# A change to a kernel

A Trainium2 kernel in raw Bass. Each change is traced through the code before it is run; then its result is given, and at the end why.

## The inputs

The reference program's inputs, by name, type and shape:

~~~text
x: float32 [16, 128, 256]
ctx_2048: float32 [16, 128, 256]
L0_xattn_Wq: float32 [512, 256]
L0_xattn_Wk: float32 [256, 64]
L0_xattn_Wv: float32 [256, 64]
L0_xattn_Wsk: float32 [256, 64]
L0_xattn_Wsv: float32 [256, 64]
L0_xattn_Wo: float32 [256, 256]
L0_ffn_w1: float32 [1024, 256]
L0_ffn_w2: float32 [256, 1024]
~~~

## The kernel

This version passes the check below. Parts that the changes do not touch are left out, as marked.

~~~python
from contextlib import ExitStack
import concourse.bass as bass
from concourse import mybir
F32 = mybir.dt.float32
BF16 = mybir.dt.bfloat16
U16 = mybir.dt.uint16
ALU = mybir.AluOpType
ACT = mybir.ActivationFunctionType
AX = mybir.AxisListType
P = 128
HID = 256
H = 32
HK = 8
G = H // HK
D = HID // H
BLK = 32
NI = P // BLK
W_SSM = 64
W_ATT = 32
WIN_S = W_SSM + BLK
WIN_A = W_ATT + BLK
WIN = WIN_S + WIN_A
NB = 16
NPAIR = NB // 2
DFF = 1024
LN_EPS = 1e-5
Q_EPS = 1e-5
MAGIC = 1.5 * 2.0 ** 23
WINDOW = ((W_SSM, WIN_S + BLK), (BLK, WIN), (0, WIN), (0, WIN))
Q_PART = (0, 0, 1, 0, 2, 1)
K_PART = (0, 1, 0, 2, 0, 1)
NCOMB = len(Q_PART)
DATA_ROWS = NCOMB * D
MASK_ROW = 64
SCORE_ROWS = 96
DH = D * HK
MAX_ROW = 96
ALL_ROWS = 99
CONST_ROWS = ALL_ROWS - DATA_ROWS
def score_constants():
    import numpy as np
    def bits(a):
        u = np.ascontiguousarray(a, dtype=np.float32).view(np.uint32).astype(np.uint64)
        return ((u + 0x7FFF + ((u >> 16) & 1)) >> 16).astype(np.uint16)
    def value(b):
        return (b.astype(np.uint32) << 16).view(np.float32)
    def parts(a):
        a = np.asarray(a, np.float32)
        out = []
        for _ in range(3):
            b = bits(a)
            out.append(b)
            a = a - value(b)
        return out
# ... lines 55 to 69 left out
    at = MASK_ROW - DATA_ROWS
# ... lines 71 to 78 left out
def xattn_ffn(nc, x_d, ctx_d, wq_d, wk_d, wv_d, wsk_d, wsv_d, wo_d, w1_d, w2_d, qc_d, kc_d, id_d, out_d, v_d):
    with ExitStack() as stack:
        def sb(name, shape, dt=F32):
            return stack.enter_context(nc.sbuf_tensor(name, shape, dt))
        def sem(name):
            return stack.enter_context(nc.semaphore(name))
        def sem2(name):
            return [sem(f"{name}_{i}") for i in range(2)]
# ... lines 87 to 90 left out
        ident = sb("ident", [P, P])
        ident_b = sb("ident_b", [P, P], BF16)
# ... lines 93 to 121 left out
        stats2 = sb("stats2", [P, 6])
        stats_x1 = sb("stats_x1", [P, NB, 6])
        x1_now = sb("x1_now", [P, HID])
        mv1 = sb("mv1", [P, NB, 2])
        mv2 = sb("mv2", [P, NB, 2])
        rstd1 = sb("rstd1", [P, NB])
        nmr1 = sb("nmr1", [P, NB])
        rstd2 = sb("rstd2", [P, NB])
        small = sb("small", [P, 24])
        rows_of = sb("rows_of", [P, 3, 2])
        neg_half = sb("neg_half", [P, NB])
        w1_t = sb("w1_t", [P, 2, DFF], BF16)
        w2_t = sb("w2_t", [P, 8, HID], BF16)
        ffn_s = sb("ffn_s", [P, 5, NB])
        psum = stack.enter_context(nc.psum_tensor("psum", [P, 8, 512], F32))
        bank_s = [psum[:, 0, :], psum[:, 1, :]]
        bank_t = [psum[:, 2, :], psum[:, 3, :]]
        bank_pv = psum[:, 4, :]
        bank_tr = psum[:, 5, :]
        bank_q = psum[:, 6, :]
        bank_k = psum[:, 7, :]
        bank_tr_b = bank_tr.bitcast(BF16)
        pr0 = probs[:, 0].rearrange("p a b -> p (a b)")
        pr1 = probs[:, 1].rearrange("p a b -> p (a b)")
        w1_raw = pr0[:, 0:2048]
        w2_raw = pr0[:, 2048:4096]
        w1_q = pr1[:, 0:1024].bitcast(BF16).rearrange("p (a d) -> p a d", a=8)
        w2_q = pr1[:, 1024:2048].bitcast(BF16).rearrange("p (a f) -> p a f", a=2)
        junk = pr1[:, 2048:4096]
        xn2 = act_t
        xq = xn[:].rearrange("p b d -> p (b d)").bitcast(BF16).rearrange("p (n d) -> p n d", n=4)
        xq_t = wq_both[:].rearrange("p a k d -> p (a k d)").bitcast(BF16).rearrange("p (n k t) -> p n k t", n=NB, k=2)
        q1 = q_aug[:, 1].rearrange("p a b c d -> p (a b c d)")
        k1 = k_aug[:, 1].rearrange("p a b c d -> p (a b c d)")
        h_act = q1[:, 0:4096].bitcast(F32).rearrange("p (s f) -> p s f", s=2)
        h_rnd = q1[:, 4096:8192].bitcast(F32).rearrange("p (s f) -> p s f", s=2)
        h_q = k1[:, 0:2048].rearrange("p (s f) -> p s f", s=2)
        h_t = k1[:, 2048:4096].rearrange("p (s f t) -> p s f t", s=2, f=8)
        y_out = k1[:, 4096:5120].bitcast(F32).rearrange("p (s d) -> p s d", s=2)
        x_first, x_rest, id_in, tab_in, wq_in, wkv_in, wo_in = (sem(n) for n in (
            "x_first", "x_rest", "id_in", "tab_in", "wq_in", "wkv_in", "wo_in"))
        tab2_in, w12_in = sem("tab2_in"), sem("w12_in")
        ctx_in_s, qk_moved, v_stored, v_staged, m_moved = map(sem2, ("ctx_loaded", "qk_moved", "v_stored", "v_staged", "m_moved"))
        (wq_ready, wk_ready, ident_ready, const_ready, v_zero, ln1_stats, ln1_rstd, xn_ready,
         act_t_done, act_t_out, q_proj, q_high, q_rest_s, q_parts, k_proj, k_high, k_rest_s, k_parts,
         v_proj, v_out, v_ready, s_done, s_max, nm_step, nm_ready, nm_t_done, nm_t_out, st_done, exp_done,
         pv_done, den_ready, o_ready, wo_done, x1_ready, ln2_stats, ln2_agg, q_mid, k_mid, bn_step, bn2_step, k_low, turn_done, quotient, x1_kept, ln1_factor, ones_ready, rows_step) = (sem(n) for n in (
             "wq_ready", "wk_ready", "ident_ready", "const_ready", "v_zero", "ln1_stats", "ln1_rstd", "xn_ready",
             "act_t_done", "act_t_out", "q_proj", "q_high", "q_rest_s", "q_parts", "k_proj", "k_high", "k_rest_s",
             "k_parts", "v_proj", "v_out", "v_ready", "s_done", "s_max", "nm_step", "nm_ready", "nm_t_done", "nm_t_out",
             "st_done", "exp_done", "pv_done", "den_ready", "o_ready", "wo_done", "x1_ready", "ln2_stats", "ln2_agg", "q_mid", "k_mid",
             "bn_step", "bn2_step", "k_low", "turn_done", "quotient", "x1_kept", "ln1_factor", "ones_ready", "rows_step"))
        (w_sq, w_sum, w_ms, w_rms, w_scale, w1_step, w2_step, w1_quant, w2_quant, w_trans, w_trans_out, ln2_step, ln2_factor,
         xn2_ready, xq_step, xq_scale, xn2_round, xq_ready, xq_trans, xq_t_out,
         h_done, h_gelu, h_max, h_floor, h_scale, h_round, h_quant, h_undo, h_trans, h_t_act, h_t_dve, y_mm, y_ready) = (
             sem(n) for n in (
                 "w_sq", "w_sum", "w_ms", "w_rms", "w_scale", "w1_step", "w2_step", "w1_quant", "w2_quant", "w_trans",
                 "w_trans_out", "ln2_step", "ln2_factor", "xn2_ready", "xq_step", "xq_scale", "xn2_round", "xq_ready",
                 "xq_trans", "xq_t_out", "h_done", "h_gelu", "h_max", "h_floor", "h_scale", "h_round", "h_quant",
                 "h_undo", "h_trans", "h_t_act", "h_t_dve", "y_mm", "y_ready"))
        y_stored = sem2("y_stored")
        T_STEPS = {4: (0,), 5: (1, 2), 6: (3, 4), 7: (5, 6), 8: (7,)}
        WEIGHT_STEPS = {4: 0, 5: 1, 6: 2, 7: 3}
        START = 1
        def wait(eng, s, value):
            if not isinstance(value, int) or value > 0:
                eng.wait_ge(s, value)
        def token_tile(buf, n):
            if isinstance(n, int):
                return buf[:, n, :]
            return buf[:, bass.ds(n, 1), :].rearrange("p o f -> p (o f)")
        def column(buf, n):
            if isinstance(n, int):
                return buf[:, n:n + 1]
            return buf[:, bass.ds(n, 1)]
        def active(it, p, u):
            J = 2 * it + p
            if not isinstance(J, int):
                return True, True, True, True
            s = 2 * J - 3 + u
            return J < NPAIR, 0 <= s < NB, 0 <= s - 1 < NB, 0 <= s - 2 < NB
        def run(eng, body, first=2, last=4):
            for it in range(first):
                body(it, 0)
                body(it, 1)
            with eng.Fori(first, last) as it:
                body(it, 0)
                body(it, 1)
            for J in range(2 * last, NPAIR + 3):
                body(J // 2, J % 2)
        def run_ffn(step, extra, eng):
            for i in range(8):
                if i:
                    step(i // 2, i % 2)
                extra(i)
            with eng.Fori(4, NB // 2) as it:
                step(it, 0)
                step(it, 1)
            for i in range(NB, NB + 3):
                step(i // 2, i % 2)
        def tile_of(it, p, lag):
            n = 2 * it + p - lag
            if isinstance(n, int) and not 0 <= n < NB:
                return None
            return n, (p + lag) % 2, it + (p - lag) // 2
        def q_out(gl, c):
            return bank_q[DH * gl:DH * gl + DH, 2 * P * c:2 * P * c + 2 * P].rearrange("p (n q) -> p n q", q=BLK)
        def key_windows(rows, first, blocks, width):
            a = rows[:, :, first:first + width]
            return bass.AP(tensor=a.tensor, offset=a.offset, ap=[a.ap[0], a.ap[1], [BLK, blocks], [1, width]])
        block = stack.enter_context(nc.Block())
        @block.sync
        def _(sp):
# ... lines 235 to 241 left out
            V_ROW = 2 * HK * D
            def v_rows(par, src, dims):
                a = v_d[par, src]
                return bass.AP(tensor=a.tensor, offset=a.offset, ap=dims)
            def tables(par, done):
                for b in range(2):
                    sp.dma_start(q_aug[DATA_ROWS:ALL_ROWS, par, :, b].rearrange("p h i q -> p h (i q)").bitcast(U16),
                                 qc_d).then_inc(done, 16)
                sp.dma_start(k_aug[DATA_ROWS:ALL_ROWS, par].rearrange("p h b i w -> p (h b) (i w)").bitcast(U16),
                             kc_d.unsqueeze(1).to_broadcast([CONST_ROWS, 2 * HK, NI * WIN])).then_inc(done, 16)
            tables(0, tab_in)
            def body(it, p):
                J = 2 * it + p
# ... lines 255 to 297 left out
            with sp.Fori(0, NB // 2) as it:
                for p in range(2):
                    n = 2 * it + p
                    sp.wait_ge(y_ready, n + 1)
                    sp.dma_start(out_d[bass.ds(n, 1)].rearrange("o t d -> (o t) d"), y_out[:, p, :]).then_inc(y_stored[p], 16)
            for p in range(2):
                sp.wait_ge(y_stored[p], 16 * (START + NB // 2))
        @block.tensor
        def _(pe):
            def transposes(b, it, p, J):
                wait(pe, xn_ready, 2 * J + b + 1)
                wait(pe, ctx_in_s[p], 16 * (it + 1))
                wait(pe, act_t_out, 2 * J + b)
                wait(pe, nm_t_out, 2 * J - 3)
                for c in range(4):
                    src = ctx_in[:, p, b, :] if c < 2 else xn[:, b, :]
                    mm = pe.transpose(bank_tr[:, c * P:(c + 1) * P], src[:, (c % 2) * P:(c % 2 + 1) * P], ident[:])
                mm.then_inc(act_t_done, 1)
            def project_q(piece, J):
                c, half = piece // 2, piece % 2
                if piece == 0:
                    wait(pe, act_t_out, 2 * J + 2)
                    wait(pe, q_rest_s, J)
                for k in range(2 * half, 2 * half + 2):
                    mm = pe.matmul(bank_q[:, 256 * c:256 * c + 256], wq[:, k, c, :], act_t[:, k, :],
                                   start=(k == 0), stop=(k == 3))
                if piece == 3:
                    mm.then_inc(q_proj, 1)
            def project_k(J):
                wait(pe, v_out, J)
                for k in range(2):
                    for src in range(2):
                        mm = pe.matmul(bank_k[DH * src:DH * src + DH, 0:256], wk[:, 2 * src + k, :], act_t[:, 2 * src + k, :],
                                       start=(k == 0), stop=(k == 1))
                mm.then_inc(k_proj, 1)
            def project_v(J):
                wait(pe, k_rest_s, J + 1)
                for src in range(2):
                    for b in range(2):
                        at = 128 * src + 64 * b
                        for k in range(2):
                            mm = pe.matmul(bank_k[:, at:at + 64], act_t[:, 2 * src + k, b * P:(b + 1) * P],
                                           wkv_raw[:, 2 * src + k, 1, :], start=(k == 0), stop=(k == 1))
                mm.then_inc(v_proj, 1)
# ... lines 342 to 353 left out
            def maxima(s, J):
                wait(pe, nm_ready, s + 1)
                wait(pe, act_t_out, min(2 * J + 2, NB) if isinstance(J, int) else 2 * J + 2)
                wait(pe, nm_t_out, s)
                for i in range(NI):
                    src = nm_split[:, i + (i > 1), :, :].rearrange("p a h -> p (a h)")
                    mm = pe.transpose(bank_tr_b[0:3 * HK, P * i:P * i + P], src, ident_b[:])
                mm.then_inc(nm_t_done, 1)
            def scores_t(grp, t, par, u):
# ... lines 363 to 366 left out
                def q_of(hk, i):
                    return q_aug[rows, par, hk, u, i, :]
                def main(hk, i, at):
                    return pe.matmul(out[:, at:at + P], k_aug[rows, par, hk, u, i, BLK:WIN], q_of(hk, i),
                                     start=True, stop=True)
# ... lines 372 to 375 left out
                else:
# ... lines 377 to 382 left out
                    for quad in range(4):
                        hk, i = head_a + quad % 2, 2 + quad // 2
                        mm = pe.matmul(out[32 * quad:32 * quad + 32, 3 * P:4 * P], k_aug[rows, par, hk, u, i, 0:BLK],
                                       q_of(hk, i), start=True, stop=True, tile_position=(0, 32 * quad))
                    mm.then_inc(st_done, 1)
            PIECES = [(0, 0, 1, 0), (0, 1, 2, 0), (0, 2, 3, 0), (0, 3, 1, 1), (1, 0, 2, 1), (1, 1, 3, 1),
                      (1, 2, 0, 2), (1, 3, 2, 3), (1, 3, 3, 4)]
            def values(n, par_v, b, t, J, u):
                if n == 0:
                    wait(pe, exp_done, 8 * t + 8)
                    wait(pe, v_ready, J - 2 + u)
                    wait(pe, x1_ready, START + t)
                grp, col, i, kind = PIECES[n]
                for c in range(4):
# ... lines 397 to 404 left out
                if n == len(PIECES) - 1:
                    mm.then_inc(pv_done, 1)
            def project_out(t, J):
                pe.wait_ge(wo_in, 256)
                wait(pe, o_ready, START + t + 1)
                for c in range(2):
                    mm = pe.matmul(bank_pv[:, 0:HID], o_t[:, c, :], wo[:, c, :], start=(c == 0), stop=(c == 1))
                mm.then_inc(wo_done, 1)
            def body(it, p):
                J = 2 * it + p
                for u in range(2):
# ... lines 416 to 421 left out
                    for k in range(12):
# ... lines 423 to 451 left out
                        if at == (1, 0) and k == 3:
                            pe.wait_ge(w_sq, 2)
                            pe.matmul(bank_pv[:, 0:2], ones[:], small[:, 0:2], start=True, stop=True).then_inc(w_sum, 1)
                        if at == (1, 1) and k in WEIGHT_STEPS:
                            transpose_weights(WEIGHT_STEPS[k])
                        if at == (2, 0) and k == 3:
                            pe.wait_ge(w_trans_out, 4)
                    if has_s:
                        maxima(s, J)
            def transpose_weights(m):
                pe.wait_ge(w2_quant if m < 2 else w1_quant, 1)
                wait(pe, w_trans_out, max(m - 2, 0))
                dst = psum[:, 2 + m % 3, :].bitcast(BF16)
                for a in range(8):
                    src = w2_q[:, m, P * a:P * a + P] if m < 2 else w1_q[:, a, P * (m - 2):P * (m - 2) + P]
                    mm = pe.transpose(dst[:, P * a:P * a + P], src, ident_b[:])
                mm.then_inc(w_trans, 1)
            def transpose_xq(g):
                pe.wait_ge(xq_ready, g + 1)
                pe.wait_ge(v_out, NPAIR)
                wait(pe, xq_t_out, g)
                dst = bank_k.bitcast(BF16)
                for a in range(8):
                    mm = pe.transpose(dst[:, P * a:P * a + P], xq[:, a // 2, P * (a % 2):P * (a % 2) + P], ident_b[:])
                mm.then_inc(xq_trans, 1)
            pe.wait_ge(id_in, 16)
            pe.wait_ge(ident_ready, 1)
            pe.wait_ge(wq_ready, 1)
            pe.wait_ge(wk_ready, 1)
            def body_guarded(it, p):
                J = 2 * it + p
                if isinstance(J, int) and J == 1:
                    pe.wait_ge(tab_in, 48)
                    pe.wait_ge(v_zero, 1)
                if isinstance(J, int) and J == 1:
                    pe.wait_ge(tab2_in, 48)
                body(it, p)
            def up(n, slot):
                if isinstance(n, int) and n == 0:
                    pe.wait_ge(s_max, 8 * NB)
                if isinstance(n, int) and n == 1:
                    pe.wait_ge(exp_done, 8 * NB)
                wait(pe, h_gelu, n - 1)
                wait(pe, xq_t_out, n // 4 + 1 if isinstance(n, int) else 4)
                for half in range(2):
                    for k in range(2):
                        if isinstance(n, int):
                            sta = xq_t[:, n, k, :]
                        else:
                            sta = xq_t[:, bass.ds(n, 1), k, :].rearrange("p o t -> p (o t)")
                        mm = pe.matmul(psum[:, 2 * slot + half, :], sta, w1_t[:, k, 512 * half:512 * half + 512],
                                       start=(k == 0), stop=(k == 1))
                mm.then_inc(h_done, 1)
            def turn(n, slot):
                wait(pe, h_quant, n + 1)
                if isinstance(n, int) and n == 0:
                    pe.wait_ge(o_ready, START + NB)
                    pe.wait_ge(nm_t_out, NB)
                wait(pe, h_t_act, n)
                wait(pe, h_t_dve, n)
                for f in range(8):
                    dst = psum[:, 4 + f // 4, :].bitcast(BF16)
                    mm = pe.transpose(dst[:, P * (f % 4):P * (f % 4) + P], h_q[:, slot, P * f:P * f + P], ident_b[:])
                mm.then_inc(h_trans, 1)
            def down(n, slot):
                if isinstance(n, int) and n == 0:
                    pe.wait_ge(x1_ready, START + NB)
                wait(pe, h_t_act, n + 1)
                wait(pe, h_t_dve, n + 1)
                wait(pe, y_ready, n)
                for f in range(8):
                    mm = pe.matmul(psum[:, 6, 0:HID], h_t[:, slot, f, :], w2_t[:, f, :], start=(f == 0), stop=(f == 7))
                mm.then_inc(y_mm, 1)
            def step(it, p):
                for lag, stage in ((0, up), (2, turn), (3, down)):
                    tile = tile_of(it, p, lag)
                    if tile:
                        stage(*tile[:2])
            def extra(i):
                if i == 3:
                    transpose_xq(2)
                if i == 6:
                    transpose_xq(3)
                if i == 7:
                    pe.wait_ge(xq_t_out, 4)
            run(pe, body_guarded)
            run_ffn(step, extra, pe)
        @block.scalar
        def _(act):
            act.dma_start(ident[:], id_d).then_inc(id_in, 16)
            act.dma_start(wq_raw[:], wq_d.rearrange("(k p) n -> p k n", p=P)).then_inc(wq_in, 16)
            def body(it, p):
                J = 2 * it + p
                def empty_transposes(b):
                    wait(act, act_t_done, 2 * J + b + 1)
                    wait(act, v_proj, J)
                    nc.scalar.activation(act_t[:, :, b * P:(b + 1) * P], bank_tr.rearrange("p (c t) -> p c t", c=4),
                                         ACT.Copy).then_inc(act_t_out, 1)
                def high_part_of_q():
                    wait(act, q_proj, J + 1)
                    wait(act, qk_moved[1 - p], 192 * (it + (p + 1) // 2))
                    for gl in range(2):
                        for c in range(2):
                            ins = nc.scalar.activation(q_split[:, 0, :, 2 * c + gl, :], q_out(gl, c), ACT.Copy)
                    ins.then_inc(q_high, 1)
                def high_part_of_k():
                    wait(act, k_proj, J + 1)
                    wait(act, k_parts, J)
                    nc.scalar.activation(k_split[:, 0, :, W_SSM:], bank_k[:, 0:256].rearrange("p (b t) -> p b t", b=2),
                                         ACT.Copy).then_inc(k_high, 1)
                def v_from_bank():
                    wait(act, v_proj, J + 1)
                    wait(act, v_stored[1 - p], 16 * (it + (p + 1) // 2))
                    nc.scalar.activation(v_tok[:].rearrange("p s b n -> p (s b n)"), bank_k[:, 0:256],
                                         ACT.Copy).then_inc(v_out, 1)
                def exponents(grp, t, par):
                    wait(act, st_done, 8 * t + grp + 1)
                    if grp == 0:
                        wait(act, pv_done, START + t - 1)
                    nc.scalar.activation(probs[:, par, grp, :], bank_t[grp % 2], ACT.Exp).then_inc(exp_done, 1)
                def max_rows(u, s):
                    wait(act, nm_t_done, s + 1)
                    b, par = 1 - u, 1 - p if u else p
                    wait(act, m_moved[b], 16 * (J - 2 + u))
                    nc.scalar.activation(nm_rows[:, b].rearrange("r g t -> r (g t)"), bank_tr_b[0:3 * HK, 0:512],
                                         ACT.Copy).then_inc(nm_t_out, 1)
                    wait(act, nm_t_out, s + 1)
                    act.dma_start(q_aug[MAX_ROW:ALL_ROWS, par, :, b].rearrange("p h i q -> p h (i q)"),
                                  nm_rows[:, b].rearrange("r g t -> r (g t)")).then_inc(m_moved[b], 16)
                def normalise(b):
                    n = 2 * J + b
                    wait(act, ln1_factor, 1 if isinstance(J, int) and J < 5 else 2)
                    wait(act, act_t_done, 2 * J)
                    nc.scalar.activation(xn[:, b, :], token_tile(x_all, n), ACT.Identity, bias=column(nmr1, n),
                                         scale=column(rstd1, n)).then_inc(xn_ready, 1)
                for u in range(2):
                    has_a, has_s, has_t, has_v = active(it, p, u)
# ... lines 589 to 592 left out
                    for k in range(1, 12):
                        if isinstance(J, int) and (J, u, k) == (1, 0, 1):
                            act.wait_ge(w12_in, 32)
                            nc.scalar.activation(junk, w1_raw, ACT.Square, accum_out=small[:, 0:1]).then_inc(w_sq, 1)
                            act.wait_ge(w_sq, 1)
                            nc.scalar.activation(junk, w2_raw, ACT.Square, accum_out=small[:, 1:2]).then_inc(w_sq, 1)
                        if isinstance(J, int) and (J, u) == (1, 1) and k in WEIGHT_STEPS:
                            weights_out(WEIGHT_STEPS[k])
# ... lines 601 to 619 left out
            def weights_out(m):
                act.wait_ge(w_trans, m + 1)
                src = psum[:, 2 + m % 3, :].bitcast(BF16)
                if m < 2:
                    dst, src = w2_t[:, :, P * m:P * m + P], src.rearrange("p (f d) -> p f d", f=8)
                else:
                    dst = w1_t[:, m - 2, :]
                nc.scalar.activation(dst, src, ACT.Copy).then_inc(w_trans_out, 1)
            def xq_t_from_bank(g):
                act.wait_ge(xq_trans, g + 1)
                nc.scalar.activation(xq_t[:, 4 * g:4 * g + 4].rearrange("p n k t -> p (n k t)"), bank_k.bitcast(BF16),
                                     ACT.Copy).then_inc(xq_t_out, 1)
            magic = small[:, 20:21]
            def gelu(n, slot):
                act.wait_ge(h_done, n + 1)
                wait(act, h_round, n - 1)
                nc.scalar.activation(h_act[:, slot, :], psum[:, 2 * slot:2 * slot + 2, :].rearrange("p a b -> p (a b)"),
                                     ACT.Gelu, scale=column(ffn_s[:, 1, :], n)).then_inc(h_gelu, 1)
            def round_h(n, slot):
                act.wait_ge(h_scale, n + 1)
                wait(act, h_quant, n - 1)
                nc.scalar.activation(h_rnd[:, slot, :], h_act[:, slot, :], ACT.Identity, bias=magic,
                                     scale=column(ffn_s[:, 2, :], n)).then_inc(h_round, 1)
            def transposed_out(n, slot):
                act.wait_ge(h_trans, n + 1)
                wait(act, y_mm, n - 1)
                nc.scalar.activation(h_t[:, slot, 0:4].rearrange("p f t -> p (f t)"),
                                     psum[:, 4, 0:256].bitcast(BF16), ACT.Copy).then_inc(h_t_act, 1)
            def step(it, p):
                for lag, stage in ((0, gelu), (1, round_h), (2, transposed_out)):
                    tile = tile_of(it, p, lag)
                    if tile:
                        stage(*tile[:2])
            def extra(i):
                if i == 4:
                    xq_t_from_bank(2)
                if i == 6:
                    xq_t_from_bank(3)
            run(act, body)
            run_ffn(step, extra, act)
        @block.gpsimd
        def _(pool):
            nc.gpsimd.memset(neg_half[:], -0.5).then_inc(const_ready, 1)
            pool.wait_ge(const_ready, 1)
            def rstd(dst, mv, n0, n1, step, done, base):
                nc.gpsimd.tensor_scalar(dst[:, n0:n1], mv[:, n0:n1, 1], LN_EPS, None, ALU.add).then_inc(step, 1)
                pool.wait_ge(step, base)
                nc.gpsimd.tensor_tensor(dst[:, n0:n1], dst[:, n0:n1], neg_half[:, n0:n1], ALU.pow).then_inc(done, 1)
            pool.wait_ge(ln1_stats, 2)
            rstd(rstd1, mv1, 0, 2, bn_step, ln1_rstd, 1)
# ... lines 670 to 684 left out
            def spread_v(it, p):
                J = 2 * it + p
                K = 1 - p
                wait(pool, v_staged[K], 96 * (it + (p + 1) // 2))
                wait(pool, pv_done, START + 2 * J - 4)
                for e in range(2):
                    for i in range(3):
# ... lines 692 to 699 left out
            def body(it, p):
                J = 2 * it + p
                if not isinstance(J, int) or 1 <= J < NPAIR:
# ... lines 703 to 706 left out
                    nc.gpsimd.tensor_tensor(mid[:, 0:P], flat[:, 0:P], ones[0:DH, :], ALU.mult)
                    nc.gpsimd.tensor_scalar(mid[:, P:], flat[:, P:], 1.0, None, ALU.mult).then_inc(q_mid, 1)
                    wait(pool, q_mid, J + 1)
                    nc.gpsimd.tensor_tensor(q_split[:, 2].rearrange("p n g q -> p (n g q)"), flat, mid,
                                            ALU.subtract).then_inc(q_parts, 1)
                    wait(pool, k_rest_s, J + 1)
                    wait(pool, k_parts, J)
                    nc.gpsimd.tensor_tensor(k_split[:, 1, 0, W_SSM:], k_rest[:, 0, :], ones[:], ALU.mult)
                    nc.gpsimd.tensor_scalar(k_split[:, 1, 1, W_SSM:], k_rest[:, 1, :], 1.0, None, ALU.mult).then_inc(k_mid, 1)
                    wait(pool, k_mid, J + 1)
                    nc.gpsimd.tensor_tensor(k_split[:, 2, :, W_SSM:], k_rest[:], k_split[:, 1, :, W_SSM:],
                                            ALU.subtract).then_inc(k_low, 1)
                if isinstance(J, int) and J == 0:
                    ln1_factors(2, 10, 2, 1)
                    ln1_factors(10, NB, 4, 2)
                    pool.wait_ge(w_ms, 1)
                    nc.gpsimd.tensor_tensor(small[:, 4:6], small[:, 2:4], neg_half[:, 0:2], ALU.pow).then_inc(w_rms, 1)
                if isinstance(J, int) and J == NPAIR:
                    ln2_factors(0, 12, 1)
# ... lines 726 to 737 left out
            def normalise_x1(g):
                pool.wait_ge(x1_kept, 4 * g + 4)
                pool.wait_ge(ln2_factor, 1 if g < 3 else 2)
                wait(pool, xq_ready, g)
                pool.wait_ge(v_proj, NPAIR)
                for n in range(4 * g, 4 * g + 4):
                    ins = nc.gpsimd.tensor_scalar(xn2[:, n % 4, :], x_all[:, n, :], mv2[:, n, 0:1], rstd2[:, n:n + 1],
                                                  ALU.subtract, ALU.mult)
                ins.then_inc(xn2_ready, 1)
            def round_xn2(g):
                pool.wait_ge(xq_scale, g + 1)
                for n in range(4 * g, 4 * g + 4):
                    ins = nc.gpsimd.tensor_scalar(xn2[:, n % 4, :], xn2[:, n % 4, :], ffn_s[:, 4, n:n + 1], MAGIC,
                                                  ALU.mult, ALU.add)
                ins.then_inc(xn2_round, 1)
            def ln1_factors(n0, n1, base, done):
                cols = slice(n0, n1)
                pool.wait_ge(ln1_stats, n1)
                rstd(rstd1, mv1, n0, n1, bn_step, ln1_rstd, base)
                pool.wait_ge(ln1_rstd, done + 1)
                nc.gpsimd.tensor_tensor(nmr1[:, cols], mv1[:, cols, 0], rstd1[:, cols], ALU.mult).then_inc(bn_step, 1)
                pool.wait_ge(bn_step, base + 1)
                nc.gpsimd.tensor_scalar(nmr1[:, cols], nmr1[:, cols], -1.0, None, ALU.mult).then_inc(ln1_factor, 1)
            def ln2_factors(n0, n1, done):
                pool.wait_ge(ln2_agg, done)
                rstd(rstd2, mv2, n0, n1, ln2_step, ln2_factor, done)
            run(pool, body, 1)
        @block.vector
        def _(dve):
            for n, s in enumerate((pv_done, o_ready, wo_done, x1_ready)):
                nc.vector.memset(small[:, 20 + n:21 + n], MAGIC).then_inc(s, START)
            for p in range(2):
                nc.vector.memset(small[:, 8 + p:9 + p], 0.0).then_inc(y_stored[p], 16 * START)
            nc.vector.memset(ones[:], 1.0).then_inc(ones_ready, 1)
            nc.vector.memset(k_split[:], 0.0).then_inc(nm_step, 1)
            def ln1_stats_of(n):
                nc.vector.bn_stats(stats[:], x_all[:, n, :]).then_inc(nm_step, 1)
                dve.wait_ge(nm_step, 2 + n)
                nc.vector.bn_aggr(mv1[:, n, :], stats[:]).then_inc(ln1_stats, 1)
                dve.wait_ge(ln1_stats, n + 1)
            nc.vector.memset(rows_of[:], 0.0).then_inc(rows_step, 1)
            dve.wait_ge(rows_step, 1)
            for e in range(2):
                nc.vector.memset(rows_of[64 * e:64 * e + 64, 0, e:e + 1], 1.0).then_inc(rows_step, 1)
            for quad in range(4):
                e = quad % 2
                nc.vector.memset(rows_of[32 * quad:32 * quad + 32, 1 + quad // 2, e:e + 1], 1.0).then_inc(rows_step, 1)
            dve.wait_ge(rows_step, 7)
            dve.wait_ge(x_first, 16)
            for n in range(2):
                ln1_stats_of(n)
            dve.wait_ge(id_in, 16)
            nc.vector.tensor_copy(ident_b[:], ident[:]).then_inc(ident_ready, 1)
            def normalise_first(b):
                dve.wait_ge(ln1_rstd, 1)
                nc.vector.tensor_scalar(xn[:, b, :], x_all[:, b, :], mv1[:, b, 0:1], rstd1[:, b:b + 1],
                                        ALU.subtract, ALU.mult).then_inc(xn_ready, 1)
            dve.wait_ge(wq_in, 16)
            for c in range(2):
                for gl in range(2):
                    src = wq_raw[:].rearrange("p k (h g d) -> p k d h g", h=HK, g=G)[:, :, :, :, 2 * c + gl]
                    dst = wq[:, :, c, DH * gl:DH * gl + DH].rearrange("p k (d h) -> p k d h", d=D)
                    last = nc.vector.tensor_scalar(dst, src, float(D) ** -0.5, None, ALU.mult)
            last.then_inc(wq_ready, 1)
            dve.wait_ge(wkv_in, 64)
            nc.vector.tensor_copy(wk[:].rearrange("p k (d h) -> p k d h", d=D),
                                  wkv_raw[:, :, 0, :].rearrange("p k (h d) -> p k d h", d=D)).then_inc(wk_ready, 1)
            def maximum(hk, s):
                wait(dve, s_done, 8 * s + hk + 1)
                bank = bank_s[hk % 2]
                nc.vector.tensor_reduce(neg_max[:, 0:3, hk:hk + 1], bank[:, 0:192].rearrange("p (a b) -> p a b", a=3), AX.X,
                                        ALU.max, negate=True)
                nc.vector.tensor_reduce(neg_max[:, 3:5, hk:hk + 1], bank[:, 192:512].rearrange("p (a b) -> p a b", a=2), AX.X,
                                        ALU.max, negate=True).then_inc(s_max, 1)
            def split_maxima(s, base):
                wait(dve, s_max, 8 * s + 8)
# ... lines 814 to 817 left out
                dve.wait_ge(nm_step, base + 2)
                nc.vector.tensor_tensor(nm_rest[:], neg_max[:], nm_split[:, :, 0, :], ALU.subtract).then_inc(nm_step, 1)
                dve.wait_ge(nm_step, base + 3)
                nc.vector.tensor_copy(nm_split[:, :, 1, :], nm_rest[:]).then_inc(nm_step, 1)
                dve.wait_ge(nm_step, base + 4)
                nc.vector.tensor_tensor(nm_split[:, :, 2, :], nm_rest[:], nm_split[:, :, 1, :],
                                        ALU.subtract).then_inc(nm_ready, 1)
            def divide(t):
                wait(dve, pv_done, START + t + 1)
                nc.vector.transpose(turned[:], bank_pv).then_inc(turn_done, 1)
                cells = turned[:].rearrange("p (n e d) -> p n e d", n=16, e=4)
# ... lines 829 to 838 left out
                wait(dve, quotient, t + 1)
                wait(dve, wo_done, START + t)
                nc.vector.transpose(o_t[:].rearrange("p c t -> p (c t)"), packed[:].rearrange("p n g e d -> p (n g e d)")).then_inc(
                    o_ready, 1)
            def residual(t):
                wait(dve, wo_done, START + t + 1)
                x1 = token_tile(x_all, t)
                nc.vector.tensor_tensor(x1_now[:], x1, bank_pv[:, 0:HID], ALU.add).then_inc(x1_ready, 1)
                wait(dve, x1_ready, START + t + 1)
                nc.vector.tensor_scalar(x1, x1_now[:], 1.0, None, ALU.mult).then_inc(x1_kept, 1)
                nc.vector.bn_stats(stats2[:], x1_now[:]).then_inc(bn2_step, 1)
                wait(dve, bn2_step, t + 1)
                nc.vector.tensor_scalar(token_tile(stats_x1, t), stats2[:], 1.0, None, ALU.mult).then_inc(ln2_stats, 1)
            def rest_of_q(J):
                wait(dve, q_high, J + 1)
                wait(dve, q_parts, J)
                for gl in range(2):
                    for c in range(2):
                        ins = nc.vector.tensor_tensor(q_rest[:, :, 2 * c + gl, :], q_out(gl, c), q_split[:, 0, :, 2 * c + gl, :],
                                                      ALU.subtract)
                ins.then_inc(q_rest_s, 1)
            def first_parts_of_q():
                flat = q_rest[:].rearrange("p n g q -> p (n g q)")
                mid, low = (q_split[:, n].rearrange("p n g q -> p (n g q)") for n in (1, 2))
                dve.wait_ge(q_rest_s, 1)
                nc.vector.tensor_copy(mid, flat).then_inc(q_mid, 1)
                dve.wait_ge(q_mid, 1)
                nc.vector.tensor_tensor(low, flat, mid, ALU.subtract).then_inc(q_parts, 1)
            def first_parts_of_k():
                dve.wait_ge(k_rest_s, 1)
                nc.vector.tensor_copy(k_split[:, 1, :, W_SSM:], k_rest[:]).then_inc(k_mid, 1)
                dve.wait_ge(k_mid, 1)
                nc.vector.tensor_tensor(k_split[:, 2, :, W_SSM:], k_rest[:], k_split[:, 1, :, W_SSM:],
                                        ALU.subtract).then_inc(k_low, 1)
            def rest_of_k(J):
                wait(dve, k_high, J + 1)
                wait(dve, k_low, J)
                nc.vector.tensor_tensor(k_rest[:], bank_k[:, 0:256].rearrange("p (b t) -> p b t", b=2),
                                        k_split[:, 0, :, W_SSM:], ALU.subtract).then_inc(k_rest_s, 1)
            def windows_of_k(parity, pairs, moved):
                wait(dve, k_low, pairs)
                wait(dve, qk_moved[1 - parity], 192 * moved)
                for part in range(3):
                    nc.vector.tensor_copy(k_win[:, part, :, :, 0:WIN_S], key_windows(k_split[0:DH, part], 0, NI, WIN_S))
                    nc.vector.tensor_copy(k_win[:, part, :, 1:NI, WIN_S:WIN],
                                          key_windows(k_split[DH:P, part], W_SSM, NI - 1, WIN_A))
                nc.vector.tensor_copy(k_win[:, :, :, 0, WIN_S:WIN], k_split[DH:P, :, :, W_SSM:W_SSM + WIN_A]).then_inc(k_parts, 1)
            NM0 = 1 + NB
            def body(it, p):
                J = 2 * it + p
                for u in range(2):
# ... lines 890 to 927 left out
                        residual(s - 2)
                    if at == (0, 1):
                        for n in range(10, NB):
                            ln1_stats_of(n)
                    if at == (1, 0):
                        dve.wait_ge(w_sum, 1)
                        nc.vector.tensor_scalar(small[:, 2:4], bank_pv[:, 0:2], 1.0 / (DFF * HID), Q_EPS, ALU.mult,
                                                ALU.max).then_inc(w_ms, 1)
                        dve.wait_ge(w_rms, 1)
                        ternary(w2_raw, 1, w2_q, w2_step, w2_quant)
                        ternary(w1_raw, 0, w1_q, w1_step, w1_quant)
                        nc.vector.reciprocal(small[:, 6:8], small[:, 4:6]).then_inc(w_scale, 1)
                    if at == (NPAIR + 1, 1):
                        xq_of(1)
                    if at == (NPAIR + 2, 0):
                        ln2_moments(12, NB)
            def ternary(raw, which, dst, stepped, done):
                nc.vector.tensor_scalar(raw, raw, small[:, 4 + which:5 + which], MAGIC, ALU.mult, ALU.add).then_inc(stepped, 1)
                dve.wait_ge(stepped, 1)
                nc.vector.tensor_scalar(raw, raw, MAGIC - 1.0, MAGIC + 1.0, ALU.max, ALU.min).then_inc(stepped, 1)
                dve.wait_ge(stepped, 2)
                nc.vector.tensor_scalar(dst.rearrange("p a d -> p (a d)"), raw, MAGIC, None, ALU.subtract).then_inc(done, 1)
            def ln2_moments(n0, n1):
                dve.wait_ge(ln2_stats, n1)
                for n in range(n0, n1):
                    last = nc.vector.bn_aggr(mv2[:, n, :], stats_x1[:, n, :])
                last.then_inc(ln2_agg, 1)
            def floor_of(g):
                n = slice(4 * g, 4 * g + 4)
                dve.wait_ge(xn2_ready, g + 1)
                dve.wait_ge(w_scale, 1)
                nc.vector.tensor_reduce(ffn_s[:, 0, n], xn2[:], AX.X, ALU.max, apply_absolute_value=True).then_inc(xq_step, 1)
                dve.wait_ge(xq_step, 2 * g + 1)
                nc.vector.tensor_scalar(ffn_s[:, 0, n], ffn_s[:, 0, n], Q_EPS, 1.0 / 127.0, ALU.max, ALU.mult).then_inc(
                    xq_step, 1)
                dve.wait_ge(xq_step, 2 * g + 2)
                nc.vector.tensor_scalar(ffn_s[:, 1, n], ffn_s[:, 0, n], small[:, 6:7], None, ALU.mult)
                nc.vector.reciprocal(ffn_s[:, 4, n], ffn_s[:, 0, n]).then_inc(xq_scale, 1)
            def xq_of(g):
                dve.wait_ge(xn2_round, g + 1)
                wait(dve, xq_trans, g)
                nc.vector.tensor_scalar(xq[:].rearrange("p n d -> p (n d)"), xn2[:].rearrange("p n d -> p (n d)"), MAGIC,
                                        None, ALU.subtract).then_inc(xq_ready, 1)
            def largest(n, slot):
                wait(dve, h_gelu, n + 1)
                nc.vector.tensor_reduce(column(ffn_s[:, 0, :], n), h_act[:, slot, :], AX.X, ALU.max,
                                        apply_absolute_value=True).then_inc(h_max, 1)
            def transposed_out(n, slot):
                wait(dve, h_trans, n + 1)
                wait(dve, y_mm, n - 1)
                nc.vector.tensor_copy(h_t[:, slot, 4:8].rearrange("p f t -> p (f t)"),
                                      psum[:, 5, 0:256].bitcast(BF16)).then_inc(h_t_dve, 1)
            def floor_h(n, slot):
                am = column(ffn_s[:, 0, :], n)
                wait(dve, h_max, n + 1)
                nc.vector.tensor_scalar(am, am, Q_EPS, 1.0 / 127.0, ALU.max, ALU.mult).then_inc(h_floor, 1)
            def scale_of(n, slot):
                wait(dve, h_floor, n + 1)
                nc.vector.reciprocal(column(ffn_s[:, 2, :], n), column(ffn_s[:, 0, :], n)).then_inc(h_scale, 1)
            def take_magic(n, slot):
                wait(dve, h_round, n + 1)
                wait(dve, h_trans, n - 1)
                nc.vector.tensor_scalar(h_q[:, slot, :], h_rnd[:, slot, :], MAGIC, None, ALU.subtract).then_inc(h_quant, 1)
            def finish(n, slot, earlier):
                wait(dve, y_mm, n + 1)
                wait(dve, h_undo, n + 1)
                wait(dve, y_stored[slot], 16 * (START + earlier))
                nc.vector.scalar_tensor_tensor(out=y_out[:, slot, :], in0=psum[:, 6, 0:HID],
                                               scalar=column(ffn_s[:, 3, :], n), in1=token_tile(x_all, n), op0=ALU.mult,
                                               op1=ALU.add).then_inc(y_ready, 1)
            def step(it, p):
                tile = tile_of(it, p, 0)
                if tile:
                    largest(*tile[:2])
                before = tile_of(it, p, 2)
                if before:
                    transposed_out(*before[:2])
                if tile:
                    floor_h(*tile[:2])
                rounded = tile_of(it, p, 1)
                if rounded:
                    take_magic(*rounded[:2])
                if tile:
                    scale_of(*tile[:2])
                last = tile_of(it, p, 3)
                if last:
                    finish(*last)
                if tile:
                    undo_scale(*tile[:2])
            def undo_scale(n, slot):
                nc.vector.tensor_scalar(column(ffn_s[:, 3, :], n), column(ffn_s[:, 0, :], n), small[:, 7:8], None,
                                        ALU.mult).then_inc(h_undo, 1)
            def extra(i):
                if i == 0:
                    floor_of(2)
                if i == 2:
                    xq_of(2)
                if i == 4:
                    floor_of(3)
                if i == 5:
                    xq_of(3)
            run(dve, body)
            run_ffn(step, extra, dve)
_INS = ["x", "ctx_2048", "L0_xattn_Wq", "L0_xattn_Wk", "L0_xattn_Wv", "L0_xattn_Wsk", "L0_xattn_Wsv", "L0_xattn_Wo",
        "L0_ffn_w1", "L0_ffn_w2"]
def kernel(**inputs):
# ... lines 1034 to 1039 left out
    def give(name, a):
        arrays[f"in_{name}_dram"] = a
        args.append(nc.dram_tensor(f"in_{name}_dram", a.shape, _mybir.dt.from_np(a.dtype), kind="ExternalInput").ap())
# ... lines 1043 to 1048 left out
    args.append(nc.dram_tensor("out_0_dram", (NB, P, HID), F32, kind="ExternalOutput").ap())
    args.append(nc.dram_tensor("v_scratch", (2, 2, P, 2 * HK * D), F32).ap())
# ... lines 1051 to 1054 left out
~~~

## The check

Each version is built for the chip and then run in the instruction-level simulator with its race detector on. The run must end, and the outputs must be finite and agree with the reference within bounds. A version can fail by a data race, a semaphore race, a deadlock, NaN or inf, wrong values, a read of memory that it has not written, or a refusal by the build. The simulator fills memory that was never written with NaN and refuses most reads of bytes that still belong to an earlier tile.

## Change 1, to the kernel above

~~~diff
--- before.py
+++ after.py
@@ -3,6 +3,7 @@
 from concourse import mybir
 F32 = mybir.dt.float32
 BF16 = mybir.dt.bfloat16
+F16 = mybir.dt.float16
 U16 = mybir.dt.uint16
 ALU = mybir.AluOpType
 ACT = mybir.ActivationFunctionType
@@ -26,6 +27,7 @@
 LN_EPS = 1e-5
 Q_EPS = 1e-5
 MAGIC = 1.5 * 2.0 ** 23
+OFFSET = 1.5 * 2.0 ** 10
 WINDOW = ((W_SSM, WIN_S + BLK), (BLK, WIN), (0, WIN), (0, WIN))
 Q_PART = (0, 0, 1, 0, 2, 1)
 K_PART = (0, 1, 0, 2, 0, 1)
@@ -131,7 +133,10 @@
         rows_of = sb("rows_of", [P, 3, 2])
         neg_half = sb("neg_half", [P, NB])
         w1_t = sb("w1_t", [P, 2, DFF], BF16)
-        w2_t = sb("w2_t", [P, 8, HID], BF16)
+        w2_t = sb("w2_t", [P, 8, HID], F16)
+        ident_h = sb("ident_h", [P, P], F16)
+        minus_off = sb("minus_off", [P, P], F16)
+        w2_sum = sb("w2_sum", [P, HID], F16)
         ffn_s = sb("ffn_s", [P, 5, NB])
         psum = stack.enter_context(nc.psum_tensor("psum", [P, 8, 512], F32))
         bank_s = [psum[:, 0, :], psum[:, 1, :]]
@@ -154,9 +159,8 @@
         q1 = q_aug[:, 1].rearrange("p a b c d -> p (a b c d)")
         k1 = k_aug[:, 1].rearrange("p a b c d -> p (a b c d)")
         h_act = q1[:, 0:4096].bitcast(F32).rearrange("p (s f) -> p s f", s=2)
-        h_rnd = q1[:, 4096:8192].bitcast(F32).rearrange("p (s f) -> p s f", s=2)
-        h_q = k1[:, 0:2048].rearrange("p (s f) -> p s f", s=2)
-        h_t = k1[:, 2048:4096].rearrange("p (s f t) -> p s f t", s=2, f=8)
+        h_q = k1[:, 0:2048].bitcast(F16).rearrange("p (s f) -> p s f", s=2)
+        h_t = k1[:, 2048:4096].bitcast(F16).rearrange("p (s f t) -> p s f t", s=2, f=8)
         y_out = k1[:, 4096:5120].bitcast(F32).rearrange("p (s d) -> p s d", s=2)
         x_first, x_rest, id_in, tab_in, wq_in, wkv_in, wo_in = (sem(n) for n in (
             "x_first", "x_rest", "id_in", "tab_in", "wq_in", "wkv_in", "wo_in"))
@@ -173,11 +177,11 @@
              "bn_step", "bn2_step", "k_low", "turn_done", "quotient", "x1_kept", "ln1_factor", "ones_ready", "rows_step"))
         (w_sq, w_sum, w_ms, w_rms, w_scale, w1_step, w2_step, w1_quant, w2_quant, w_trans, w_trans_out, ln2_step, ln2_factor,
          xn2_ready, xq_step, xq_scale, xn2_round, xq_ready, xq_trans, xq_t_out,
-         h_done, h_gelu, h_max, h_floor, h_scale, h_round, h_quant, h_undo, h_trans, h_t_act, h_t_dve, y_mm, y_ready) = (
+         h_done, h_gelu, h_max, h_floor, h_scale, h_quant, w2_summed, h_undo, h_trans, h_t_act, h_t_dve, y_mm, y_ready) = (
              sem(n) for n in (
                  "w_sq", "w_sum", "w_ms", "w_rms", "w_scale", "w1_step", "w2_step", "w1_quant", "w2_quant", "w_trans",
                  "w_trans_out", "ln2_step", "ln2_factor", "xn2_ready", "xq_step", "xq_scale", "xn2_round", "xq_ready",
-                 "xq_trans", "xq_t_out", "h_done", "h_gelu", "h_max", "h_floor", "h_scale", "h_round", "h_quant",
+                 "xq_trans", "xq_t_out", "h_done", "h_gelu", "h_max", "h_floor", "h_scale", "h_quant", "w2_summed",
                  "h_undo", "h_trans", "h_t_act", "h_t_dve", "y_mm", "y_ready"))
         y_stored = sem2("y_stored")
         T_STEPS = {4: (0,), 5: (1, 2), 6: (3, 4), 7: (5, 6), 8: (7,)}
@@ -510,17 +514,19 @@
                 wait(pe, h_t_act, n)
                 wait(pe, h_t_dve, n)
                 for f in range(8):
-                    dst = psum[:, 4 + f // 4, :].bitcast(BF16)
-                    mm = pe.transpose(dst[:, P * (f % 4):P * (f % 4) + P], h_q[:, slot, P * f:P * f + P], ident_b[:])
+                    dst = psum[:, 4 + f // 4, :].bitcast(F16)
+                    mm = pe.transpose(dst[:, P * (f % 4):P * (f % 4) + P], h_q[:, slot, P * f:P * f + P], ident_h[:])
                 mm.then_inc(h_trans, 1)
             def down(n, slot):
                 if isinstance(n, int) and n == 0:
                     pe.wait_ge(x1_ready, START + NB)
+                    pe.wait_ge(w2_summed, 1)
                 wait(pe, h_t_act, n + 1)
                 wait(pe, h_t_dve, n + 1)
                 wait(pe, y_ready, n)
+                pe.matmul(psum[:, 6, 0:HID], minus_off[:], w2_sum[:], start=True, stop=False)
                 for f in range(8):
-                    mm = pe.matmul(psum[:, 6, 0:HID], h_t[:, slot, f, :], w2_t[:, f, :], start=(f == 0), stop=(f == 7))
+                    mm = pe.matmul(psum[:, 6, 0:HID], h_t[:, slot, f, :], w2_t[:, f, :], start=False, stop=(f == 7))
                 mm.then_inc(y_mm, 1)
             def step(it, p):
                 for lag, stage in ((0, up), (2, turn), (3, down)):
@@ -629,22 +635,22 @@
                 act.wait_ge(xq_trans, g + 1)
                 nc.scalar.activation(xq_t[:, 4 * g:4 * g + 4].rearrange("p n k t -> p (n k t)"), bank_k.bitcast(BF16),
                                      ACT.Copy).then_inc(xq_t_out, 1)
-            magic = small[:, 20:21]
+            offset = small[:, 20:21]
             def gelu(n, slot):
                 act.wait_ge(h_done, n + 1)
-                wait(act, h_round, n - 1)
+                wait(act, h_quant, n - 1)
                 nc.scalar.activation(h_act[:, slot, :], psum[:, 2 * slot:2 * slot + 2, :].rearrange("p a b -> p (a b)"),
                                      ACT.Gelu, scale=column(ffn_s[:, 1, :], n)).then_inc(h_gelu, 1)
             def round_h(n, slot):
                 act.wait_ge(h_scale, n + 1)
-                wait(act, h_quant, n - 1)
-                nc.scalar.activation(h_rnd[:, slot, :], h_act[:, slot, :], ACT.Identity, bias=magic,
-                                     scale=column(ffn_s[:, 2, :], n)).then_inc(h_round, 1)
+                wait(act, h_trans, n - 1)
+                nc.scalar.activation(h_q[:, slot, :], h_act[:, slot, :], ACT.Identity, bias=offset,
+                                     scale=column(ffn_s[:, 2, :], n)).then_inc(h_quant, 1)
             def transposed_out(n, slot):
                 act.wait_ge(h_trans, n + 1)
                 wait(act, y_mm, n - 1)
                 nc.scalar.activation(h_t[:, slot, 0:4].rearrange("p f t -> p (f t)"),
-                                     psum[:, 4, 0:256].bitcast(BF16), ACT.Copy).then_inc(h_t_act, 1)
+                                     psum[:, 4, 0:256].bitcast(F16), ACT.Copy).then_inc(h_t_act, 1)
             def step(it, p):
                 for lag, stage in ((0, gelu), (1, round_h), (2, transposed_out)):
                     tile = tile_of(it, p, lag)
@@ -765,10 +771,11 @@
         @block.vector
         def _(dve):
             for n, s in enumerate((pv_done, o_ready, wo_done, x1_ready)):
-                nc.vector.memset(small[:, 20 + n:21 + n], MAGIC).then_inc(s, START)
+                nc.vector.memset(small[:, 20 + n:21 + n], OFFSET).then_inc(s, START)
             for p in range(2):
                 nc.vector.memset(small[:, 8 + p:9 + p], 0.0).then_inc(y_stored[p], 16 * START)
             nc.vector.memset(ones[:], 1.0).then_inc(ones_ready, 1)
+            nc.vector.memset(minus_off[:], -OFFSET)
             nc.vector.memset(k_split[:], 0.0).then_inc(nm_step, 1)
             def ln1_stats_of(n):
                 nc.vector.bn_stats(stats[:], x_all[:, n, :]).then_inc(nm_step, 1)
@@ -787,6 +794,7 @@
             for n in range(2):
                 ln1_stats_of(n)
             dve.wait_ge(id_in, 16)
+            nc.vector.tensor_copy(ident_h[:], ident[:])
             nc.vector.tensor_copy(ident_b[:], ident[:]).then_inc(ident_ready, 1)
             def normalise_first(b):
                 dve.wait_ge(ln1_rstd, 1)
@@ -937,6 +945,11 @@
                         ternary(w2_raw, 1, w2_q, w2_step, w2_quant)
                         ternary(w1_raw, 0, w1_q, w1_step, w1_quant)
                         nc.vector.reciprocal(small[:, 6:8], small[:, 4:6]).then_inc(w_scale, 1)
+                    if at == (2, 0):
+                        dve.wait_ge(w_trans_out, 4)
+                        with nc.allow_low_precision("sums of eight of -1, 0 and 1 are exact"):
+                            nc.vector.tensor_reduce(w2_sum[:], w2_t[:].rearrange("p f d -> p d f"), AX.X, ALU.add).then_inc(
+                                w2_summed, 1)
                     if at == (NPAIR + 1, 1):
                         xq_of(1)
                     if at == (NPAIR + 2, 0):
@@ -976,7 +989,7 @@
                 wait(dve, h_trans, n + 1)
                 wait(dve, y_mm, n - 1)
                 nc.vector.tensor_copy(h_t[:, slot, 4:8].rearrange("p f t -> p (f t)"),
-                                      psum[:, 5, 0:256].bitcast(BF16)).then_inc(h_t_dve, 1)
+                                      psum[:, 5, 0:256].bitcast(F16)).then_inc(h_t_dve, 1)
             def floor_h(n, slot):
                 am = column(ffn_s[:, 0, :], n)
                 wait(dve, h_max, n + 1)
@@ -984,10 +997,6 @@
             def scale_of(n, slot):
                 wait(dve, h_floor, n + 1)
                 nc.vector.reciprocal(column(ffn_s[:, 2, :], n), column(ffn_s[:, 0, :], n)).then_inc(h_scale, 1)
-            def take_magic(n, slot):
-                wait(dve, h_round, n + 1)
-                wait(dve, h_trans, n - 1)
-                nc.vector.tensor_scalar(h_q[:, slot, :], h_rnd[:, slot, :], MAGIC, None, ALU.subtract).then_inc(h_quant, 1)
             def finish(n, slot, earlier):
                 wait(dve, y_mm, n + 1)
                 wait(dve, h_undo, n + 1)
@@ -1004,9 +1013,6 @@
                     transposed_out(*before[:2])
                 if tile:
                     floor_h(*tile[:2])
-                rounded = tile_of(it, p, 1)
-                if rounded:
-                    take_magic(*rounded[:2])
                 if tile:
                     scale_of(*tile[:2])
                 last = tile_of(it, p, 3)
~~~

### Trace

1. The main hunks in order:
- `F16` and `OFFSET = 1536` are added.
- `w2_t` becomes F16. New buffers are `ident_h` [128,128], `minus_off` [128,128] and `w2_sum` [128,256], all F16.
- `h_rnd` goes. `h_q` and `h_t` keep their bytes in `k1` and are read as F16.
- Semaphore `h_round` gives its place to `w2_summed` in both lists.
- PE `turn`: banks 4 and 5 are viewed as F16, with `ident_h`.
- PE `down`: waits on `w2_summed` and issues a ninth matmul first, into bank 6.
- ACT: `gelu` waits on `h_quant`. `round_h` writes `h_q` directly, waits on `h_trans` and increments `h_quant`. The F16 view is used in `transposed_out`.
- DVE: `small[:, 20:24]` becomes OFFSET. Added are a memset of `minus_off`, a copy into `ident_h` and a reduce at (2, 0). `take_magic` goes.

2. Do the two semaphore lists still pair up? The targets read `h_scale, h_quant, w2_summed, h_undo`, and the strings read `"h_scale", "h_quant", "w2_summed", "h_undo"`. They pair. The printed users of `h_round` were `gelu`, `round_h` and `take_magic`; each was changed or removed.

3. Does the arithmetic round to integers? `h_act * ffn_s[2]` lies in about [-127, 127], so adding 1536 gives 1409 to 1663. F16 in [1024, 2048) has spacing 1, so the write to `h_q` rounds to an integer. The Trainium skill says ScalarE computes in fp32 with one fused scale and bias. At 1536 the fp32 spacing is 2^-13, so a value within 2^-14 of a half may round to the tie first and then move one step. That affects roughly one element in ten thousand by one quantum, far below what an output bound on a 1024-term sum should notice.

4. Is the offset removed exactly? The eight products sum (q+1536)·w over 1024 rows. The first matmul adds the sum over k of -1536·`w2_sum[k, d]`, where `w2_sum[k, d]` is the sum of `w2_t[k, f, d]` over f, an integer in [-8, 8]. `minus_off` is constant, so each output row gets the same term, and 1536 times the column sum cancels. Magnitudes stay below 1663·1024 + 1536·1024, about 3.3 million, under 2^24, so fp32 accumulation is exact. `finish` then multiplies by `ffn_s[3]` as before.

5. Are the PSUM flags right? The minus matmul has `start=True, stop=False`; f = 0..7 have `start=False`, with stop at 7. All nine write `psum[:, 6, 0:HID]`, so the first clears and overwrites and the rest add. The first comes after `wait(pe, y_ready, n)`, so bank 6 was already read by `finish(n-1)`.

6. Transposes: input `h_q`, identity `ident_h` and output view are all F16. Offsets `P * (f % 4)` with 128 elements per run give even-length, 4-byte-aligned runs, the case in which the Trainium skill's page on PSUM says each element lands at its own address. Four blocks are 512 F16 elements, matching `psum[:, 4, 0:256].bitcast(F16)`. The weight transposes remain BF16 throughout; ACT converts -1, 0 and 1 to F16 exactly.

7. Who writes the new constants, and is PE ordered after them? `tensor_copy(ident_h)` has no increment but sits before `tensor_copy(ident_b...).then_inc(ident_ready, 1)`, and PE waits `ident_ready`. The Trainium skill calls the VectorE queue strict FIFO. `memset(minus_off)` precedes many incrementing DVE instructions, among them the reduce that gives `w2_summed`, which PE awaits in `down(0)`. The copy's source follows `dve.wait_ge(id_in, 16)`.

8. The reduce: DVE at (2, 0) waits `w_trans_out` 4. ACT increments it in `weights_out(m)` at (1, 1), k = 4..7, covering `w2_t` for m = 0 and 1, both 128-column halves. Those need PE transposes at (1, 1) and the quantised weights, which DVE made at (1, 0). Could DVE's wait close a cycle? Nothing in the printed chain for m = 3 needs DVE work from (2, 0), and DVE has already issued its (1, 1) work. J = 2 is static, since `run` unrolls it = 0 and 1. The computation of `at` and parts of the bodies are left out, but PE uses the same `at == (2, 0)`. Nothing writes `w2_t` later. The F16 output is inside `allow_low_precision`, and its operands are in SBUF.

9. Slot reuse of `h_q`. For n = 0 and 1, `h_trans` needs ≤ 0, so there is no wait. For n = 2, `h_trans` ≥ 1 means `turn(0)` has read slot 0. For n = 15 it needs 14, meaning `turn(13)`, the same slot. PE's `turn(n)` waits `h_quant` n+1, now produced by ACT alone, in order. No other increment can meet it.

10. Slot reuse of `h_act`. `gelu(2)` waits `h_quant` 1: `round_h(0)` has read slot 0. DVE's `largest(0)` read it before `h_scale` 1, which `round_h(0)` awaited. `gelu(15)` waits 14, given by `round_h(13)`. The read of `h_act(n)` in `round_h(n)` is on the same engine as its write, but `h_scale` n+1 follows `h_max`, which follows `h_gelu` n+1, so completion is covered.

11. Does the shorter chain deadlock? Step i on ACT is gelu(i), round_h(i-1), transposed_out(i-2). `round_h(i-1)` needs `turn(i-3)`, issued in PE's previous step; `turn(i-2)` needs `h_quant` i-1, from ACT's previous step. PE's `up(i)` needs `h_gelu` i-1, from an earlier step. DVE runs largest, transposed_out, floor, scale with no wait on a later ACT event: its `transposed_out(i-2)` needs `turn(i-2)`, which needs `round_h(i-2)`, which needs `scale_of(i-2)` from an earlier DVE step. No cycle.

12. ACT is now the first writer of `h_q`, bytes of `k_aug[:, 1]`. Does PE still read those as keys? `round_h(0)` comes in `step(0, 1)`, after `gelu(1)` waits `h_done` 2. `run_ffn` skips step 0, whose call must lie in left-out lines, but `up(1)` is issued after `run` ends, behind every score matmul. Matmuls complete in program order by the Trainium skill's page on TensorE, so `h_done` 2 covers the key reads. DMAs into that half were awaited by PE before its reads.

13. `small[:, 20:21]` now holds OFFSET; its only printed reader is `round_h`. xq rounding uses the MAGIC immediate on both sides and is untouched. The added space is 1 KiB per partition; the total cannot be formed.

14. Weighing: no fault is found. The riskiest new access is ACT's write of `h_q` over the key bytes, closed by `act.wait_ge(h_done, n + 1)` in `gelu(1)`. The remaining doubt is the builder's view of F16 operands and the left-out lines. The forecast is that it passes.

Verdict before the run: it passes the check (chance of passing: 87 in 100).

### Result

The version failed with a data race.

~~~text
PsumBankConflict: PSUM bank conflict (core 0): PE WRITE(psum) and the earlier DVE READ(psum) both use PSUM bank 4, partitions 0-31, and nothing orders them: the earlier instruction is DVE instruction #669 and engine PE is only synchronized with DVE instructions through #667.
Prior Instruction I-4940 : DVE TensorTensor wait:S[wo_done]>=17 out=[dt.float32@x1_now_set:[[256, 128], [1, 256]]] in=[dt.float32@x_all_set+3840:[[4096, 128], [1, 256]], dt.float32@psum_set+2048:[[4096, 128], [1, 256]]] op=AluOpType.add  update:S[x1_ready]++1
Current Instruction I-2571 :  PE Matmult wait:S[nm_t_out]>=16 out=[dt.float16@psum_set+4096:[[8192, 128], [1, 128]]] in=[dt.float16@ident_h_set:[[128, 128], [1, 128]], dt.float16@k_aug_set+10240:[[20480, 128], [1, 128]]] start_tensor_calc=True stop_tensor_calc=True is_transpose=True tile_size=(128, 128) tile_position=(0, 0) 
~~~

## Trying a fix

The earlier instruction is DVE #669, `residual(15)`: it waits `wo_done` 17 = START + 15 + 1 and reads `x_all` at 3840 = 15·256 and bank 4, then raises `x1_ready` to 17. The current one is PE's transpose for `turn(0)`, writing bank 4. PE is synchronized only through DVE #667. `turn(0)` waits for `o_ready`, but `divide(15)` precedes `residual(15)`. `h_quant` used to come from DVE's `take_magic(0)`, queued behind the residual. The change moved it to ACT's `round_h`, ordered only after `scale_of(0)`, likely issued before the residual in left-out lines. PE's `x1_ready` wait in `down(0)` comes after `turn(0)`. `turn(0)` must itself wait for `x1_ready` START + NB, the read's own completion. Bank 5's printed readers before `turn(0)` are ACT's, covered by `nm_t_out`; `down` keeps its wait.

~~~diff
--- before.py
+++ after.py
@@ -511,4 +511,5 @@
                 if isinstance(n, int) and n == 0:
                     pe.wait_ge(o_ready, START + NB)
+                    pe.wait_ge(x1_ready, START + NB)
                     pe.wait_ge(nm_t_out, NB)
                 wait(pe, h_t_act, n)
~~~

The wait counts all 16 residuals plus the START increment, so bank 4 is read before the first transpose overwrites it. No later increment of `x1_ready` exists. A deadlock is unlikely: `residual(15)` itself waits for `project_out(15)`, which PE issues in `run`, ahead of `turn(0)`. The remaining risk is a second fault hidden behind this one, such as another ordering that `take_magic` supplied, or the numerical result; the printed uses of `h_q`, `h_act` and bank 6 have their own waits. Chance of passing: 86 in 100.

The patched version passed the check.

The run confirms that `turn(0)` lacked a wait for the last DVE read of bank 4; the patched version was not run on a chip. The added line cures that and keeps all of the change. It gives up only an overlap of `turn(0)` with that read. The `o_ready` wait above it and the `x1_ready` wait in `down(0)` are now implied. Two points rest on left-out lines: the exact place of `scale_of(0)`, which the message shows to lie before `residual(15)`, and that of the `project_out(15)` call.

## Why change 1 failed

The rule comes from the message and the Trainium skill's page on PSUM: a TensorE write and a VectorE read that overlap in one bank and quadrant raise `PSUM_COLLISION`, and the reader mostly gets wrong data. The result on hardware could be wrong if the two met.

Before the change, `take_magic(0)` protected these lines. It has lag 1, so it ran in `step(0, 1)`, inside `run_ffn` and behind every residual on DVE. `scale_of(0)` belongs to `step(0, 0)`, which `if i:` leaves out of `run_ffn`. The transpose that the message names comes after the `h_quant` wait, and PE is still synchronized only through DVE #667, so the tie through `h_scale` does not reach as far as the residual.

The trace in hindsight. No step asked who last read banks 4 and 5 before `turn(0)`. Steps 9 and 10 checked the moved `h_quant` only against `h_q` and `h_act`, assuming that its second producer carried the same ordering as the first. `pe.wait_ge(o_ready, START + NB)` in `turn(0)` beside `pe.wait_ge(x1_ready, START + NB)` in the later `down(0)` showed that `turn(0)` had no direct wait for the last residual. Step 12 noticed that `run_ffn` skips step 0, yet used this only for the key reads.

Step 14's "no fault is found" overlooked this fault. The arithmetic of steps 3 and 4 recounts correctly.

To carry over. When a semaphore's producer moves to another engine, list the earlier accesses of the old producer's engine that its waiters were ordered behind and that conflict with what follows the wait, PSUM bank reads included, and find a remaining order for each, direct or through other engines.
